# A change to a kernel

A Trainium2 kernel in raw Bass. Each change is traced through the code before it is run; then its result is given, and at the end why.

## The inputs

The reference program's inputs, by name, type and shape:

~~~text
L0_attn_x: float32 [1, 2048, 128]
L0_attn_Wqkv: float32 [128, 384]
L0_attn_bqkv: float32 [384]
L0_attn_Wout: float32 [128, 128]
L0_attn_bout: float32 [128]
L0_ffn_fast_b: float32 [16, 16]
L0_ffn_w_fc: float32 [512, 128]
L0_ffn_w_proj: float32 [128, 512]
L0_ffn_u: float32 [512, 16]
L0_ffn_v: float32 [16, 128]
L0_ffn_gate: float32 []
L1_attn_Wq: float32 [128, 128]
L1_attn_Wk: float32 [128, 128]
L1_attn_Wv: float32 [128, 128]
L1_attn_Wo: float32 [128, 128]
L1_ffn_wq: float32 [128, 128]
L1_ffn_wk: float32 [128, 128]
L1_ffn_wv: float32 [128, 128]
L1_ffn_wo: float32 [128, 128]
L1_ffn_w_router: float32 [128, 8]
L1_ffn_wg: float32 [8, 128, 384]
L1_ffn_wu: float32 [8, 128, 384]
L1_ffn_wd: float32 [8, 384, 128]
L1_ffn_g1: float32 [128]
L1_ffn_g2: float32 [128]
~~~

## The kernel

This version passes the check below. Parts that the changes do not touch are left out, as marked.

~~~python
from contextlib import ExitStack
import numpy as np
import concourse.bass as bass
from concourse import mybir
P = 128
S = 2048
T = S // P
H, D = 16, 8
HQ = 4
NQ = H // HQ
CH = 512
NC = S // CH
TC = CH // P
E = 8
HID = 384
HC = HID // P
F0 = 512
RANK = 16
STACK = 8 * D
KROWS = 96
Q_PARTS = (0, 1, 2, 0, 1, 2, 0, 1)
K_PARTS = (0, 0, 0, 1, 1, 1, 2, 2)
SM_SCALE = float(1.0 / np.sqrt(D))
F32 = mybir.dt.float32
BF16 = mybir.dt.bfloat16
ALU = mybir.AluOpType
ACT = mybir.ActivationFunctionType
AX = mybir.AxisListType
PAIR_OF_ONES = float(np.array([0x3F803F80], np.uint32).view(np.float32)[0])
FLOOR = -3.0e38
MASKED = -1.0e30
GROUPS = [(c, t) for c in range(NC) for t in range(TC * (c + 1))]
NG = len(GROUPS)
DIAG = [k for k, (c, t) in enumerate(GROUPS) if t >= TC * c]
LAST = [max(k for k, (c, t) in enumerate(GROUPS) if c == cc) for cc in range(NC)]
ALONE, PAIRED = 6, 3
RING = 4
def first_pass_order():
    order, late = [], []
    for cq in range(NC):
        for n, (g, i, kc) in enumerate((g, i, kc) for g in range(HQ) for i in range(TC) for kc in range(cq + 1)):
            if n == 4:
                order += late
            order.append(("max", cq, g, i, kc))
        late = [("turn", cq)]
    return order + late
UNITS = first_pass_order()
NU = len(UNITS)
LEAD = 45
RATE = 6
def first_pass_steps():
    steps = [[] for _ in range(NG)]
    for u in range(LEAD, NU - 1):
        steps[(u - LEAD) // RATE].append((0, u))
    k = (NU - 2 - LEAD) // RATE + 1
    steps[k].append((0, NU - 1))
    left = NG - 1 - k
    for u in range(LEAD):
        steps[k + 1 + u * left // LEAD].append((1, u))
    return steps
STEPS = first_pass_steps()
STAGED = 16 * (len(Q_PARTS) + len(K_PARTS) + 1)
assert NG % RING == 0
def first_bank(u, alone):
    return u % (ALONE if alone else PAIRED)
def first_free(u):
    return u + 1 + (1 if u < NU % PAIRED else 0)
class Chain:
    def __init__(self, eng, sem):
        self.eng, self.sem, self.n = eng, sem, 0
    def then(self, ins):
        self.n += 1
        ins.then_inc(self.sem, 1)
        self.eng.wait_ge(self.sem, self.n)
class Core:
    def __init__(self, nc, ctx):
        self.nc, self.ctx = nc, ctx
    def sb(self, name, shape, dt=F32):
        return self.ctx.enter_context(self.nc.sbuf_tensor(name, shape, dt))
    def sem(self, name):
        return self.ctx.enter_context(self.nc.semaphore(name))
    def dram(self, name, shape, dt):
        return self.nc.dram_tensor(name, shape, dt, kind="Internal").ap()
def fresh(eng, value, most):
    if value is None or isinstance(value, int):
        return value
    with eng.register() as reg:
        eng.reg_mov(reg, value)
        return eng.snap(reg, min_val=0, max_val=most)
def wait_apart(eng, sem, value, ticks):
    eng.wait_ge(sem, value)
    eng.sem_inc(ticks, 1)
def load(nc, core, tag, pairs):
    landed = core.sem(f"{tag}_landed")
    with nc.Block() as block:
        @block.sync
        def _(sp):
            for dst, src in pairs[0::2]:
                sp.dma_start(dst, src).then_inc(landed, 16)
            sp.wait_ge(landed, 16 * len(pairs))
        @block.scalar
        def _(act):
            for dst, src in pairs[1::2]:
                act.dma_start(dst, src).then_inc(landed, 16)
def constants(nc, core, c):
    made = core.sem("const_made")
    with nc.Block() as block:
        @block.gpsimd
        def _(pool):
            ch = Chain(pool, made)
            for name, word in (("qs", 0.0), ("ks", PAIR_OF_ONES)):
                ch.then(pool.memset(c[name][STACK:KROWS].rearrange("p a h t -> p (a h t)").bitcast(F32), word))
            ch.then(pool.memset(c["ident"][:], 0.0))
            ch.then(pool.memset(c["identb"][:], 0.0))
            ch.then(pool.memset(c["future"][:], 0.0))
            ch.then(pool.affine_select(out=c["ident"][:], in_=c["ident"][:], compare_op=ALU.not_equal, fill=1.0,
                                       base=0, pattern=[[-1, P]], channel_multiplier=1))
            ch.then(pool.affine_select(out=c["identb"][:], in_=c["identb"][:], compare_op=ALU.not_equal, fill=1.0,
                                       base=0, pattern=[[-1, P]], channel_multiplier=1))
            ch.then(pool.affine_select(out=c["future"][:], in_=c["future"][:], compare_op=ALU.is_ge, fill=MASKED,
                                       base=0, pattern=[[-1, P]], channel_multiplier=1))
def norm_transpose(nc, core, ps, ident, tag, src, tok, cols, rms_gain=None, eps=1e-5):
    st = core.sb(f"{tag}_st", [P, T, 6])
    mv = core.sb(f"{tag}_mv", [P, T, 2])
    var = core.sb(f"{tag}_var", [P, T])
    root = core.sb(f"{tag}_root", [P, T])
    rstd = core.sb(f"{tag}_rstd", [P, T])
    chain = core.sem(f"{tag}_chain")
    var_ready, root_ready = core.sem(f"{tag}_var"), core.sem(f"{tag}_root")
    tok_ready, transposed, moved = core.sem(f"{tag}_tok"), core.sem(f"{tag}_tr"), core.sem(f"{tag}_moved")
    with nc.Block() as block:
        @block.vector
        def _(dve):
            ch = Chain(dve, chain)
            for t in range(T):
                last = dve.bn_stats(st[:, t, :], src[:, t, :])
            ch.then(last)
            for t in range(T):
                last = dve.bn_aggr(mv[:, t, :], st[:, t, :])
            ch.then(last)
            if rms_gain is None:
                dve.tensor_scalar(var[:], mv[:, :, 1], eps, None, ALU.add).then_inc(var_ready, 1)
            else:
                ch.then(dve.tensor_tensor(var[:], mv[:, :, 0], mv[:, :, 0], ALU.mult))
                dve.scalar_tensor_tensor(out=var[:], in0=mv[:, :, 1], scalar=eps, in1=var[:],
                                         op0=ALU.add, op1=ALU.add).then_inc(var_ready, 1)
            dve.wait_ge(root_ready, 1)
            ch.then(dve.reciprocal(rstd[:], root[:]))
            for t in range(T):
                if rms_gain is None:
                    dve.tensor_scalar(tok[:, t, :], src[:, t, :], mv[:, t, 0:1], rstd[:, t:t + 1],
                                      ALU.subtract, ALU.mult).then_inc(tok_ready, 1)
                else:
                    dve.scalar_tensor_tensor(out=tok[:, t, :], in0=src[:, t, :], scalar=rstd[:, t:t + 1],
                                             in1=rms_gain[:], op0=ALU.mult, op1=ALU.mult).then_inc(tok_ready, 1)
        @block.scalar
        def _(act):
            act.wait_ge(var_ready, 1)
            act.activation(root[:], var[:], ACT.Sqrt).then_inc(root_ready, 1)
            for n in range(NC):
                act.wait_ge(transposed, n + 1)
                act.copy(cols[:, n * CH:(n + 1) * CH], ps[:, n, :]).then_inc(moved, 1)
        @block.tensor
        def _(pe):
            for t in range(T):
                pe.wait_ge(tok_ready, t + 1)
                ins = pe.transpose(ps[:, t // TC, (t % TC) * P:(t % TC + 1) * P], tok[:, t, :], ident[:])
                if t % TC == TC - 1:
                    ins.then_inc(transposed, 1)
def split_parts(dve, ch, src, parts, rest):
    ch.then(dve.tensor_copy(parts[:, 0, :], src))
    ch.then(dve.tensor_tensor(rest, src, parts[:, 0, :], ALU.subtract))
    ch.then(dve.tensor_copy(parts[:, 1, :], rest))
    ch.then(dve.tensor_tensor(rest, rest, parts[:, 1, :], ALU.subtract))
    return dve.tensor_copy(parts[:, 2, :], rest)
def project_values(pe, ps, cols, wv, ready, free, v):
    for n in range(NC):
        for i in range(TC):
            t = n * TC + i
            ins = pe.matmul(ps[:, 4 + n, i * P:(i + 1) * P], cols[:, t * P:(t + 1) * P], wv, start=True, stop=True)
        ins.then_inc(ready, 1)
def qkv_plain(nc, core, ps, tag, cols, wqkv, bias, bias_v, values, parts_dram):
    flat = core.sb(f"{tag}_qk", [P, 2, S])
    rest = core.sb(f"{tag}_rest", [P, S])
    parts = core.sb(f"{tag}_parts", [P, 2, 3, S], BF16)
    biask = core.sb(f"{tag}_biask", [P, 1])
    mm, moved, chain = core.sem(f"{tag}_mm"), core.sem(f"{tag}_moved"), core.sem(f"{tag}_chain")
    vmm, kb, split, stored = core.sem(f"{tag}_vmm"), core.sem(f"{tag}_kb"), core.sem(f"{tag}_split"), core.sem(f"{tag}_stored")
    with nc.Block() as block:
        @block.tensor
        def _(pe):
            for x in range(2):
                for n in range(NC):
                    if x:
                        pe.wait_ge(moved, n + 1)
                    pe.matmul(ps[:, n, :], wqkv[:, x * P:(x + 1) * P], cols[:, n * CH:(n + 1) * CH],
                              start=True, stop=True).then_inc(mm, 1)
            project_values(pe, ps, cols, wqkv[:, 2 * P:3 * P], vmm, None, None)
        @block.scalar
        def _(act):
            act.wait_ge(kb, 1)
            for x in range(2):
                for n in range(NC):
                    act.wait_ge(mm, x * NC + n + 1)
                    act.activation(flat[:, x, n * CH:(n + 1) * CH], ps[:, n, :], ACT.Identity,
                                   bias=(biask[:] if x else bias[:, 0:1]),
                                   scale=(SM_SCALE if x else 1.0)).then_inc(moved, 1)
        @block.vector
        def _(dve):
            ch = Chain(dve, chain)
            dve.tensor_scalar(biask[:], bias[:, 1:2], SM_SCALE, None, ALU.mult).then_inc(kb, 1)
            for x in range(2):
                dve.wait_ge(moved, NC * (x + 1))
                split_parts(dve, ch, flat[:, x, :], parts[:, x], rest[:]).then_inc(split, 1)
            for n in range(NC):
                dve.wait_ge(vmm, n + 1)
                dve.tensor_tensor(values[:, n * TC:(n + 1) * TC, :],
                                  ps[:, 4 + n, :].rearrange("p (a b) -> p a b", a=TC),
                                  bias_v[:].rearrange("p (o b) -> p o b", o=1).to_broadcast([P, TC, P]), ALU.add)
        @block.sync
        def _(sp):
            for x in range(2):
                sp.wait_ge(split, x + 1)
                sp.dma_start(parts_dram[x].rearrange("a p t -> p a t"), parts[:, x]).then_inc(stored, 16)
            sp.wait_ge(stored, 32)
def qkv_rope(nc, core, ps, tag, cols, wq, wqr, wk, wkr, wv, cos, sin, values, finish, k_scale, parts_dram=None,
             out=None):
    flat = out if out is not None else core.sb(f"{tag}_qk", [P, 2, S])
    turn = core.sb(f"{tag}_turn", [P, S])
    mm, used, chain = core.sem(f"{tag}_mm"), core.sem(f"{tag}_used"), core.sem(f"{tag}_chain")
    vmm, split, stored = core.sem(f"{tag}_vmm"), core.sem(f"{tag}_split"), core.sem(f"{tag}_stored")
    vmoved = core.sem(f"{tag}_vmoved")
    parts = core.sb(f"{tag}_parts", [P, 2, 3, S], BF16) if parts_dram is not None else None
    with nc.Block() as block:
        @block.tensor
        def _(pe):
            for x, (w, wr) in enumerate(((wq, wqr), (wk, wkr))):
                for n in range(NC):
                    u = x * NC + n
                    if u >= 2:
                        pe.wait_ge(used, 2 * (u - 1))
                    for y, ww in enumerate((w, wr)):
                        ins = pe.matmul(ps[:, 2 * (u % 2) + y, :], ww, cols[:, n * CH:(n + 1) * CH],
                                        start=True, stop=True)
                    ins.then_inc(mm, 1)
            project_values(pe, ps, cols, wv, vmm, None, None)
        @block.vector
        def _(dve):
            ch = Chain(dve, chain)
            for x in range(2):
                s = k_scale if x else 1.0
                for n in range(NC):
                    u = x * NC + n
                    sl = slice(n * CH, (n + 1) * CH)
                    dve.wait_ge(mm, u + 1)
                    dve.scalar_tensor_tensor(out=flat[:, x, sl], in0=ps[:, 2 * (u % 2), :], scalar=s,
                                             in1=cos[:, sl], op0=ALU.mult, op1=ALU.mult).then_inc(used, 1)
                    dve.scalar_tensor_tensor(out=turn[:, sl], in0=ps[:, 2 * (u % 2) + 1, :], scalar=s,
                                             in1=sin[:, sl], op0=ALU.mult, op1=ALU.mult).then_inc(used, 1)
                dve.wait_ge(used, 2 * NC * (x + 1))
                ch.then(dve.tensor_tensor(flat[:, x, :], flat[:, x, :], turn[:], ALU.add))
                if finish == "relu":
                    ch.then(dve.tensor_scalar(flat[:, x, :], flat[:, x, :], 0.0, None, ALU.max))
                else:
                    split_parts(dve, ch, flat[:, x, :], parts[:, x], turn[:]).then_inc(split, 1)
                    dve.wait_ge(split, x + 1)
        @block.scalar
        def _(act):
            for n in range(NC):
                act.wait_ge(vmm, n + 1)
                act.copy(values[:, n * TC:(n + 1) * TC, :],
                         ps[:, 4 + n, :].rearrange("p (a b) -> p a b", a=TC)).then_inc(vmoved, 1)
        if parts_dram is not None:
            @block.sync
            def _(sp):
                for x in range(2):
                    sp.wait_ge(split, x + 1)
                    sp.dma_start(parts_dram[x].rearrange("a p t -> p a t"), parts[:, x]).then_inc(stored, 16)
                sp.wait_ge(stored, 32)
def attention(nc, core, ps, tag, parts_dram, values, c, ctxu, scratch):
    qs, ks = c["qs"], c["ks"]
    probs = core.sb(f"{tag}_probs", [P, RING, HQ, CH])
    vq = core.sb(f"{tag}_vq", [P, T, HQ, 32])
    RC = HQ * TC
    part_max = core.sb(f"{tag}_pmax", [P, NC, RC, NC])
    neg_max = core.sb(f"{tag}_nmax", [P, NC, RC])
    max_parts = core.sb(f"{tag}_mparts", [P, NC, 2, RC], BF16)
    max_rows = core.sb(f"{tag}_mrows", [2 * RC, NC, P], BF16)
    dens = core.sb(f"{tag}_dens", [P, HQ * S // P])
    rdens = core.sb(f"{tag}_rdens", [P, HQ * S // P])
    rrows = core.sb(f"{tag}_rrows", [P, S])
    nothing = core.sb(f"{tag}_nothing", [P, 8])
    qs2 = qs[:].rearrange("p a h t -> p (a h t)")
    ks2 = ks[:].rearrange("p a h t -> p (a h t)")
    ctx2 = ctxu[:].rearrange("p a t -> p (a t)")
    QB = HQ * S
    max_dram, den_dram, rden_dram = scratch
    prepared, ticks, ticks_pool = core.sem(f"{tag}_prepared"), core.sem(f"{tag}_ticks"), core.sem(f"{tag}_ticks_pool")
    with nc.Block() as block:
        @block.vector
        def _(dve):
            dve.memset(part_max[:], FLOOR)
            dve.memset(ctxu[:, 0, :], 1.0)
            dve.memset(vq[:], 0.0).then_inc(prepared, 1)
            dve.wait_ge(prepared, 1)
            dve.memset(vq[:, :, :, D:D + 1], 1.0)
    staged = core.sem(f"{tag}_staged")
    v_placed = core.sem(f"{tag}_v_placed")
    a_scored = core.sem(f"{tag}_a_scored")
    a_free = core.sem(f"{tag}_a_free")
    neg_ready = core.sem(f"{tag}_neg_ready")
    chain = core.sem(f"{tag}_chain")
    rows_ready = core.sem(f"{tag}_rows_ready")
    max_stored = core.sem(f"{tag}_max_stored")
    max_loaded = core.sem(f"{tag}_max_loaded")
    b_scored = core.sem(f"{tag}_b_scored")
    exped = core.sem(f"{tag}_exped")
    masked = core.sem(f"{tag}_masked")
    pv_done = core.sem(f"{tag}_pv_done")
    ctx_moved = core.sem(f"{tag}_ctx_moved")
    den_out, den_in = core.sem(f"{tag}_den_out"), core.sem(f"{tag}_den_in")
    rden_made, rden_out = core.sem(f"{tag}_rden_made"), core.sem(f"{tag}_rden_out")
    rden_in, scaled = core.sem(f"{tag}_rden_in"), core.sem(f"{tag}_scaled")
    B0, O0 = 3, 7
    with nc.Block() as block:
        @block.sync
        def _(sp):
            def stage(j, buf):
                for x, (stack, which) in enumerate(((qs2, Q_PARTS), (ks2, K_PARTS))):
                    for r, part in enumerate(which):
                        sp.dma_start(
                            stack[r * D:(r + 1) * D, bass.ds(buf * QB, QB)].rearrange("d (h t) -> d h t", h=HQ),
                            parts_dram[x, part, bass.ds(j * HQ * D, HQ * D), :].rearrange("(h d) t -> d h t", h=HQ)
                        ).then_inc(staged, 16)
                sp.dma_start(qs2[STACK:STACK + 2, bass.ds(buf * QB, QB)],
                             qs2[STACK + 2:STACK + 4, bass.ds(buf * QB, QB)]).then_inc(staged, 16)
            def maxima(j, buf, cq):
                sp.wait_ge(rows_ready, j * NC + cq + 1)
                sp.dma_start(max_dram[bass.ds(j, 1), cq].rearrange("o r q -> (o r) q"),
                             max_rows[:, cq, :]).then_inc(max_stored, 16)
                sp.wait_ge(max_stored, j * 16 * NC + 16 * (NC + cq + 1))
                sp.dma_start(qs[STACK:STACK + 2, bass.ds(buf, 1), :, cq * CH:(cq + 1) * CH],
                             max_dram[bass.ds(j, 1), cq].rearrange("o (a g i) q -> a o g (i q)", a=2, g=HQ)
                             ).then_inc(max_loaded, 16)
            def normalise(j):
                sp.wait_ge(ctx_moved, j * NC + 1)
                sp.dma_start(den_dram[bass.ds(j, 1)].rearrange("o g t -> (o g) t"),
                             ctx2[D:P:32, bass.ds(j * S, S)]).then_inc(den_out, 16)
                sp.wait_ge(den_out, j * 16 + 16)
                sp.dma_start(dens[:], den_dram[bass.ds(j, 1)].rearrange("o g (a b) -> (o g a) b", b=HQ * S // P)
                             ).then_inc(den_in, 16)
                sp.wait_ge(rden_made, j + 1)
                sp.dma_start(rden_dram[bass.ds(j, 1)].rearrange("o g (a b) -> (o g a) b", b=HQ * S // P),
                             rdens[:]).then_inc(rden_out, 16)
                sp.wait_ge(rden_out, j * 16 + 16)
                sp.wait_ge(scaled, j + 1)
                for g in range(HQ):
                    sp.dma_start(rrows[32 * g:32 * g + 32, :],
                                 rden_dram[bass.ds(j, 1), g, :].to_broadcast([32, S])).then_inc(rden_in, 16)
            def body(j, ahead):
                maxima(j, j % 2, 1)
                if ahead:
                    sp.wait_ge(pv_done, j * NG + RING)
                    stage(j + 1, (j + 1) % 2)
                normalise(j)
                maxima(j, j % 2, 2)
                maxima(j, j % 2, 3)
                if ahead:
                    maxima(j + 1, (j + 1) % 2, 0)
            stage(0, 0)
            maxima(0, 0, 0)
            with sp.Fori(0, NQ - 1) as j:
                body(j, True)
            body(NQ - 1, False)
            normalise(NQ)
        @block.tensor
        def _(pe):
            def first_unit(j, buf, u, alone):
                kind, cq = UNITS[u][:2]
                bank = first_bank(u, alone)
                if alone:
                    if u >= ALONE:
                        pe.wait_ge(a_free, u - ALONE + 1 + PAIRED)
                elif kind == "turn":
                    wait_apart(pe, a_free, j * NU + first_free(u), ticks)
                else:
                    pe.wait_ge(a_free, j * NU + first_free(u))
                if kind == "turn":
                    wait_apart(pe, neg_ready, j * NC + cq + 1, ticks)
                    pe.transpose(ps[0:2 * RC, bank, 0:P // 2].bitcast(BF16),
                                 max_parts[:, cq].rearrange("p a r -> p (a r)"), c["identb"][:]).then_inc(a_scored, 1)
                    return
                _, _, g, i, kc = UNITS[u]
                diagonal = kc == cq
                w = P * (i + 1) if diagonal else CH
                ins = pe.matmul(ps[:, bank, 0:w], qs2[0:KROWS, bass.ds(buf * QB + g * S + cq * CH + i * P, P)],
                                ks2[0:KROWS, bass.ds(buf * QB + g * S + kc * CH, w)], start=True, stop=not diagonal)
                if diagonal:
                    ins = pe.matmul(ps[:, bank, w - P:w], c["identb"][:], c["future"][:], start=False, stop=True)
                ins.then_inc(a_scored, 1)
            def scores(j, buf, k, heads):
                cq, t = GROUPS[k]
                skip = max(0, t - TC * cq) * P
                for g in heads:
                    pe.wait_ge(exped, j * HQ * NG + HQ * k + g + 1)
                    pe.matmul(ps[:, B0 + g, skip:CH], ks2[0:KROWS, bass.ds(buf * QB + g * S + t * P, P)],
                              qs2[0:KROWS, bass.ds(buf * QB + g * S + cq * CH + skip, CH - skip)],
                              start=True, stop=True).then_inc(b_scored, 1)
            def product(j, k):
                cq, t = GROUPS[k]
                skip = max(0, t - TC * cq) * P
                pe.wait_ge(exped, j * HQ * NG + HQ * k + 2 * HQ)
                if k in DIAG:
                    pe.wait_ge(masked, j * len(DIAG) + DIAG.index(k) + 1)
                if t == 0:
                    pe.wait_ge(ctx_moved, j * NC + cq + 1)
                for g in range(HQ):
                    ins = pe.matmul(ps[32 * g:32 * g + 32, O0, skip:CH], vq[:, t, g, :],
                                    probs[:, k % RING, g, skip:CH], start=(t == 0), stop=(k == LAST[cq]),
                                    skip_group_check=True)
                ins.then_inc(pv_done, 1)
            def first_pass_alone():
                pe.wait_ge(staged, STAGED)
                for u in range(LEAD):
                    first_unit(0, 0, u, True)
                pe.wait_ge(a_free, LEAD + PAIRED)
            def both_passes(j, bufb, bufa, ahead):
                pe.wait_ge(v_placed, j + 1)
                entered = False
                for k in range(NG):
                    bufb, bufa = fresh(pe, bufb, 1), fresh(pe, bufa, 1)
                    share = [(n, u) for n, u in STEPS[k] if ahead or not n]
                    def some(n):
                        for on, u in share[:n]:
                            first_unit(j + on, bufa if on else bufb, u, False)
                        del share[:n]
                    if share and share[0][0] and not entered:
                        pe.wait_ge(staged, (j + 2) * STAGED)
                        entered = True
                    if GROUPS[k][1] == 0:
                        pe.wait_ge(max_loaded, j * 16 * NC + 16 * (GROUPS[k][0] + 1))
                    for heads in ((0,), (1,), (2,), (3,)):
                        some(1)
                        scores(j, bufb, k, heads)
                    some(1)
                    if k:
                        product(j, k - 1)
                    some(len(share))
                product(j, NG - 1)
            first_pass_alone()
            with pe.Fori(0, NQ - 1) as j:
                both_passes(j, j % 2, (j + 1) % 2, True)
            both_passes(NQ - 1, (NQ - 1) % 2, None, False)
        @block.scalar
        def _(act):
            def body(j):
                for k, (cq, t) in enumerate(GROUPS):
                    skip = max(0, t - TC * cq) * P
                    act.wait_ge(pv_done, j * NG + k + 1)
                    for g in range(HQ):
                        act.wait_ge(b_scored, j * HQ * NG + HQ * k + g + 1)
                        act.activation(probs[:, k % RING, g, skip:CH], ps[:, B0 + g, skip:CH],
                                       ACT.Exp).then_inc(exped, 1)
            with act.Fori(0, NQ) as j:
                body(j)
        @block.gpsimd
        def _(pool):
            def mask(j, n):
                k = DIAG[n]
                cq, t = GROUPS[k]
                skip = (t - TC * cq) * P
                tri = probs[:, k % RING, :, skip:skip + P]
                wait_apart(pool, exped, j * HQ * NG + HQ * k + 2 * HQ, ticks_pool)
                pool.affine_select(out=tri, in_=tri, compare_op=ALU.is_ge, fill=0.0, base=0,
                                   pattern=[[0, HQ], [1, P]], channel_multiplier=-1).then_inc(masked, 1)
            def scale(j):
                pool.wait_ge(rden_in, j * 64 + 64)
                ctx = ctx2[:, bass.ds(j * S, S)]
                pool.tensor_tensor(ctx, ctx, rrows[:], ALU.mult).then_inc(scaled, 1)
            pool.memset(nothing[:, 0:1], 0.0).then_inc(scaled, 1)
            with pool.Fori(0, NQ) as j:
                for n in range(len(DIAG)):
                    mask(j, n)
                    if n == 3 * TC - 1:
                        scale(j)
            scale(NQ)
        @block.vector
        def _(dve):
            def place_values(j):
                dve.tensor_copy(vq[:, :, :, 0:D],
                                values[:].rearrange("p t (q d) -> p q t d", d=HQ * D)[:, bass.ds(j, 1)]
                                .rearrange("p o t (h d) -> p (o t) h d", h=HQ)).then_inc(v_placed, 1)
            def first_unit(j, alone, u):
                kind, cq = UNITS[u][:2]
                bank = first_bank(u, alone)
                dve.wait_ge(a_scored, j * NU + u + 1)
                if kind == "turn":
                    dve.wait_ge(max_stored, j * 16 * NC + 16 * (cq + 1))
                    dve.tensor_copy(max_rows[:, cq, :], ps[0:2 * RC, bank, 0:P // 2].bitcast(BF16)
                                    ).then_inc(rows_ready, 1)
                    dve.wait_ge(rows_ready, j * NC + cq + 1)
                    dve.memset(nothing[:, 1:2], 0.0).then_inc(a_free, 1)
                    return
                _, _, g, i, kc = UNITS[u]
                w = P * (i + 1) if kc == cq else CH
                dve.tensor_reduce(part_max[:, cq, g * TC + i, kc:kc + 1], ps[:, bank, 0:w], AX.X,
                                  ALU.max).then_inc(a_free, 1)
                if (g, i, kc) == (HQ - 1, TC - 1, cq):
                    dve.wait_ge(a_free, j * NU + u + 1 + PAIRED)
                    dve.tensor_reduce(neg_max[:, cq, :], part_max[:, cq], AX.X, ALU.max, negate=True
                                      ).then_inc(chain, 1)
                    dve.wait_ge(chain, j * 2 * NC + 2 * cq + 1)
                    dve.tensor_copy(max_parts[:, cq, 0, :], neg_max[:, cq, :]).then_inc(chain, 1)
                    dve.wait_ge(chain, j * 2 * NC + 2 * cq + 2)
                    dve.tensor_tensor(max_parts[:, cq, 1, :], neg_max[:, cq, :], max_parts[:, cq, 0, :],
                                      ALU.subtract).then_inc(neg_ready, 1)
            def move_context(j, cq):
                dve.wait_ge(pv_done, j * NG + LAST[cq] + 1 + RING)
                dve.tensor_copy(ctx2[:, bass.ds(j * S + S + cq * CH, CH)], ps[:, O0, :]
                                ).then_inc(ctx_moved, 1)
            def reciprocals(j):
                dve.wait_ge(den_in, j * 16 + 16)
                dve.reciprocal(rdens[:], dens[:]).then_inc(rden_made, 1)
            def body(j, ahead):
                for k in range(NG):
                    for cq in range(NC - 1):
                        if k == LAST[cq] + 2:
                            move_context(j, cq)
                    if k == 3:
                        reciprocals(j)
                    for n, u in STEPS[k]:
                        if ahead or not n:
                            first_unit(j + n, False, u)
                move_context(j, NC - 1)
            dve.memset(nothing[:, 2:3], 0.0).then_inc(a_free, PAIRED)
            dve.memset(nothing[:, 3:4], 0.0).then_inc(exped, HQ)
            dve.memset(nothing[:, 4:5], 0.0).then_inc(pv_done, RING)
            dve.memset(nothing[:, 5:6], 0.0).then_inc(ctx_moved, 1)
            dve.memset(nothing[:, 6:7], 0.0).then_inc(max_stored, 16 * NC)
            place_values(0)
            for u in range(LEAD):
                first_unit(0, True, u)
            with dve.Fori(0, NQ - 1) as j:
                body(j, True)
                place_values(j + 1)
            body(NQ - 1, False)
            reciprocals(NQ)
def project_context(nc, core, ps, tag, ctxu, wo, base, out):
    done, chain = core.sem(f"{tag}_done"), core.sem(f"{tag}_read")
    with nc.Block() as block:
        @block.tensor
        def _(pe):
            for n in range(NC):
                for i in range(TC):
                    t = n * TC + i
                    for q in range(NQ):
                        ins = pe.matmul(ps[:, n, i * P:(i + 1) * P], ctxu[:, 1 + q, t * P:(t + 1) * P], wo[:, q, :],
                                        start=(q == 0), stop=(q == NQ - 1))
                ins.then_inc(done, 1)
        @block.vector
        def _(dve):
            for n in range(NC):
                dve.wait_ge(done, n + 1)
                sl = slice(n * TC, (n + 1) * TC)
                dve.tensor_tensor(out[:, sl, :], ps[:, n, :].rearrange("p (a b) -> p a b", a=TC), base[:, sl, :],
                                  ALU.add).then_inc(chain, 1)
def ffn0_weights(nc, core, ps, ident, w_fc, w_proj, fbT, v, uT, gate, fcT, projT):
    G = F0 // P
    sums = core.sb("f0_sums", [P, G + 1])
    scale = core.sb("f0_scale", [P, G + 1])
    half = core.sb("f0_half", [P, 2, G + 1])
    tern = core.sb("f0_tern", [P, 2, F0])
    low = core.sb("f0_low", [P, 2, F0])
    m1 = core.sb("f0_m1", [RANK, P])
    chain, made, small = core.sem("f0_chain"), core.sem("f0_made"), core.sem("f0_small")
    turned, m1_moved, lowrank = core.sem("f0_turned"), core.sem("f0_m1_moved"), core.sem("f0_lowrank")
    wide = [w_fc[:].rearrange("p a b -> p (a b)"), w_proj[:]]
    with nc.Block() as block:
        @block.vector
        def _(dve):
            ch = Chain(dve, chain)
            ch.then(dve.tensor_reduce(sums[:, 0:G], w_fc[:], AX.X, ALU.add, apply_absolute_value=True))
            ch.then(dve.tensor_reduce(sums[:, G:G + 1], w_proj[:], AX.X, ALU.add, apply_absolute_value=True))
            ch.then(dve.tensor_scalar(scale[:, 0:G], sums[:, 0:G], 1.0 / P, 1e-5, ALU.mult, ALU.max))
            ch.then(dve.tensor_scalar(scale[:, G:], sums[:, G:], 1.0 / F0, 1e-5, ALU.mult, ALU.max))
            ch.then(dve.tensor_scalar(half[:, 0, :], scale[:], 0.5, None, ALU.mult))
            ch.then(dve.tensor_scalar(half[:, 1, :], scale[:], -0.5, None, ALU.mult))
            for x in range(2):
                for g in range(G):
                    s = g if x == 0 else G
                    sl = slice(g * P, (g + 1) * P)
                    w = wide[x][:, sl]
                    ch.then(dve.tensor_scalar(tern[:, x, sl], w, half[:, 0, s:s + 1], None, ALU.is_gt))
                    ch.then(dve.tensor_scalar(low[:, x, sl], w, half[:, 1, s:s + 1], None, ALU.is_lt))
                    ch.then(dve.tensor_tensor(tern[:, x, sl], tern[:, x, sl], low[:, x, sl], ALU.subtract))
                    ch.then(dve.tensor_tensor(tern[:, x, sl], tern[:, x, sl], w, ALU.subtract))
                    ch.then(dve.tensor_tensor(tern[:, x, sl], tern[:, x, sl], w, ALU.add))
                    dve.tensor_scalar(tern[:, x, sl], tern[:, x, sl], scale[:, s:s + 1], None,
                                      ALU.mult).then_inc(made, 1)
            dve.wait_ge(small, 1)
            dve.tensor_copy(m1[:], ps[0:RANK, 2, 0:P]).then_inc(m1_moved, 1)
            dve.wait_ge(turned, 1)
            dve.tensor_copy(projT[:].rearrange("p a b -> p (a b)"), ps[:, 1, :])
            ch.then(dve.tensor_copy(fcT[:], ps[:, 0, :]))
            dve.wait_ge(lowrank, 1)
            ch.then(dve.scalar_tensor_tensor(out=fcT[:], in0=ps[:, 3, :], scalar=gate[:, 0:1], in1=fcT[:],
                                             op0=ALU.mult, op1=ALU.add))
        @block.tensor
        def _(pe):
            pe.matmul(ps[0:RANK, 2, 0:P], fbT[:], v[:], start=True, stop=True).then_inc(small, 1)
            for x in range(2):
                for g in range(G):
                    pe.wait_ge(made, x * G + g + 1)
                    ins = pe.transpose(ps[:, x, g * P:(g + 1) * P], tern[:, x, g * P:(g + 1) * P], ident[:])
            ins.then_inc(turned, 1)
            pe.wait_ge(m1_moved, 1)
            pe.matmul(ps[:, 3, :], m1[:], uT[:], start=True, stop=True).then_inc(lowrank, 1)
def ffn0(nc, core, ps, cols, fcT, projT, acc):
    G = F0 // P
    relu = core.sb("ffn0_relu", [P, 2, G, CH])
    up, relued, squared, down, added = (core.sem(f"ffn0_{n}") for n in ("up", "relued", "squared", "down", "added"))
    with nc.Block() as block:
        @block.tensor
        def _(pe):
            for n in range(NC + 1):
                if n < NC:
                    for g in range(G):
                        if n:
                            pe.wait_ge(relued, (n - 1) * G + g + 1)
                        pe.matmul(ps[:, g, :], fcT[:, g * P:(g + 1) * P], cols[:, n * CH:(n + 1) * CH],
                                  start=True, stop=True).then_inc(up, 1)
                if n:
# ... lines 633 to 642 left out
        def _(act):
            for n in range(NC):
                if n >= 2:
                    act.wait_ge(down, n - 1)
                for g in range(G):
                    act.wait_ge(up, n * G + g + 1)
                    act.activation(relu[:, n % 2, g, :], ps[:, g, :], ACT.Relu).then_inc(relued, 1)
        @block.vector
        def _(dve):
            for n in range(NC + 1):
                if n < NC:
                    dve.wait_ge(relued, (n + 1) * G)
                    dve.tensor_tensor(relu[:, n % 2], relu[:, n % 2], relu[:, n % 2], ALU.mult).then_inc(squared, 1)
                if n:
                    m = n - 1
                    sl = slice(m * TC, (m + 1) * TC)
                    dve.wait_ge(down, n)
                    dve.tensor_tensor(acc[:, sl, :], ps[:, 4 + m % 2, :].rearrange("p (a b) -> p a b", a=TC),
                                      acc[:, sl, :], ALU.add).then_inc(added, 1)
def linear_attention(nc, core, ps, ident, qk, values, wo, blocks, acc):
# ... lines 663 to 672 left out
    with nc.Block() as block:
        @block.tensor
        def _(pe):
# ... lines 676 to 687 left out
            for n in range(NC):
                if n >= 1:
                    pe.wait_ge(normed, n)
                pe.matmul(ps[:, 6, :], kden[:], qk[:, 0, n * CH:(n + 1) * CH], start=True, stop=True)
                pe.matmul(ps[:, 7, :], vk[:], qk[:, 0, n * CH:(n + 1) * CH], start=True, stop=True).then_inc(applied, 1)
            for n in range(NC):
                pe.wait_ge(normed, n + 1)
# ... lines 695 to 699 left out
        def _(act):
            for n in range(NC):
                act.wait_ge(turned, n + 1)
                act.copy(ktok[:, n * TC:(n + 1) * TC, :],
                         ps[:, n, :].rearrange("p (a b) -> p a b", a=TC)).then_inc(moved, 1)
        @block.vector
        def _(dve):
# ... lines 707 to 712 left out
            for n in range(NC):
                sl = slice(n * CH, (n + 1) * CH)
                dve.wait_ge(applied, n + 1)
                ch.then(dve.tensor_scalar(den[:, sl], ps[:, 6, :], 1e-6, None, ALU.add))
# ... lines 717 to 723 left out
def route(nc, core, ps, cols, w_router, order, combine):
    shape = [P, T, E]
    logits, left, pick, first, second, ex = (core.sb(f"rt_{n}", shape) for n in
                                             ("logits", "left", "pick", "first", "second", "ex"))
    best = core.sb("rt_best", [P, T])
    rank = core.sb("rt_rank", [P, T])
# ... lines 730 to 732 left out
    def wide(x):
        return x[:].rearrange("p (t o) -> p t o", o=1).to_broadcast(shape)
    with nc.Block() as block:
        @block.tensor
        def _(pe):
            for t in range(T):
                ins = pe.matmul(ps[:, 0, t * E:(t + 1) * E], cols[:, t * P:(t + 1) * P], w_router[:], start=True, stop=True)
            ins.then_inc(scored, 1)
        @block.vector
        def _(dve):
            ch = Chain(dve, chain)
            def one_hot(values, top, out):
                ch.then(dve.tensor_reduce(top[:], values[:], AX.X, ALU.max))
                ch.then(dve.tensor_tensor(pick[:], values[:], wide(top), ALU.is_equal))
                ch.then(dve.tensor_tensor(pick[:], pick[:], order[:], ALU.mult))
                ch.then(dve.tensor_reduce(rank[:], pick[:], AX.X, ALU.max))
                ch.then(dve.tensor_tensor(out[:], order[:], wide(rank), ALU.is_equal))
            dve.wait_ge(scored, 1)
            ch.then(dve.tensor_copy(logits[:], ps[:, 0, 0:T * E].rearrange("p (t e) -> p t e", e=E)))
            one_hot(logits, best, first)
            ch.then(dve.scalar_tensor_tensor(out=left[:], in0=first[:], scalar=FLOOR, in1=logits[:],
                                             op0=ALU.mult, op1=ALU.add))
            one_hot(left, best2, second)
            dve.tensor_tensor(ex[:], logits[:], wide(best), ALU.subtract).then_inc(shifted, 1)
            ch.then(dve.tensor_tensor(first[:], first[:], second[:], ALU.add))
# ... lines 758 to 763 left out
        def _(act):
            act.wait_ge(shifted, 1)
            act.activation(ex[:], ex[:], ACT.Exp).then_inc(exped, 1)
def experts(nc, core, ps, cols, wg, wu, wd, combine, acc):
    silu = core.sb("moe_silu", [P, 2, CH])
    act_ = core.sb("moe_act", [P, 2, HC, CH])
    names = ("gu", "silued", "mixed", "down", "added")
    gu, silued, mixed, down, added = (core.sem(f"moe_{n}") for n in names)
    W_UNIT = NC * HC
# ... lines 773 to 777 left out
    with nc.Block() as block:
        def weights(b):
            return wcur[:, b, 0:HID], wcur[:, b, HID:2 * HID], wcur[:, b, 2 * HID:]
        @block.tensor
        def _(pe):
            def expert(e, half):
                wgn, wun, _ = weights(half)
                pe.wait_ge(w_placed[half], e * 24 + 48)
                for n in range(NC):
                    for h in range(HC):
                        u = half * W_UNIT + n * HC + h
                        b = 2 * (u % 2)
                        pe.wait_ge(mixed, e * W_UNIT + u + 1)
                        pe.matmul(ps[:, b, :], wgn[:, h * P:(h + 1) * P], cols[:, n * CH:(n + 1) * CH],
                                  start=True, stop=True)
                        pe.matmul(ps[:, b + 1, :], wun[:, h * P:(h + 1) * P], cols[:, n * CH:(n + 1) * CH],
                                  start=True, stop=True).then_inc(gu, 1)
                    if n:
                        down_product(e, half, n - 1)
                down_product(e, half, NC - 1)
            def down_product(e, half, n):
                d = half * NC + n
                pe.wait_ge(mixed, e * W_UNIT + (d + 1) * HC + 2)
                pe.wait_ge(added, e * NC + d + 1)
                _, _, wdn = weights(half)
                for i in range(TC):
                    for h in range(HC):
                        ins = pe.matmul(ps[:, 4 + n % 2, i * P:(i + 1) * P], act_[:, n % 2, h, i * P:(i + 1) * P],
                                        wdn[:, h * P:(h + 1) * P], start=(h == 0), stop=(h == HC - 1))
                ins.then_inc(down, 1)
# ... lines 808 to 812 left out
        def _(sp):
            with sp.Fori(0, E // 2) as pair:
                e = pair * 2
                for half in range(2):
                    sp.wait_ge(down, e * NC + NC * (half + 1))
                    wgn, wun, wdn = weights(half)
                    one = bass.ds(e + half, 1)
                    sp.dma_start(wgn, wg[one].rearrange("o d h -> (o d) h")).then_inc(w_placed[half], 16)
                    sp.dma_start(wun, wu[one].rearrange("o d h -> (o d) h")).then_inc(w_placed[half], 16)
                    sp.dma_start(wdn.rearrange("p (c d) -> p c d", c=HC),
                                 wd[one].rearrange("o (c p) d -> p (o c) d", p=P)).then_inc(w_placed[half], 16)
        @block.scalar
        def _(act):
            with act.Fori(0, E // 2) as pair:
                e = pair * 2
                for u in range(2 * W_UNIT):
                    act.wait_ge(gu, e * W_UNIT + u + 1)
                    act.wait_ge(mixed, e * W_UNIT + u + 1)
                    act.activation(silu[:, u % 2, :], ps[:, 2 * (u % 2), :], ACT.Silu).then_inc(silued, 1)
        @block.vector
        def _(dve):
            def add(e, half, n):
                d = half * NC + n
                dve.wait_ge(down, e * NC + d + 1 + 2 * NC)
                for i in range(TC):
                    t = n * TC + i
                    ins = dve.scalar_tensor_tensor(out=acc[:, t, :], in0=ps[:, 4 + n % 2, i * P:(i + 1) * P],
                                                   scalar=combine2[:, bass.ds(e * T + half * T + t, 1)],
                                                   in1=acc[:, t, :], op0=ALU.mult, op1=ALU.add)
                ins.then_inc(added, 1)
# ... lines 843 to 862 left out
def build(nc, a, out):
    with ExitStack() as outer:
        core = Core(nc, outer)
        ps = outer.enter_context(nc.psum_tensor("psum", [P, 8, CH], F32))
# ... lines 867 to 877 left out
        def tokens(ap):
            return ap.rearrange("(t p) d -> p t d", p=P)
        def quad_rows(wo, dst):
            return [(dst[32 * g:32 * g + D, :, :], wo.rearrange("(q g d) n -> g d q n", q=NQ, g=HQ)[g])
                    for g in range(HQ)]
        def zero(tag, tensors):
            z = core.sem(f"{tag}_zero")
            with nc.Block() as block:
                @block.vector
                def _(dve):
                    for t in tensors:
                        dve.memset(t[:], 0.0).then_inc(z, 1)
# ... lines 890 to 915 left out
                    def _(dve):
                        for t in range(T):
                            dve.tensor_tensor(x[:, t, :], x[:, t, :], bout[:], ALU.add).then_inc(b, 1)
# ... lines 919 to 965 left out
                def _(dve):
                    dve.tensor_tensor(x[:], x[:], hid[:], ALU.add).then_inc(s, 1)
# ... lines 968 to 972 left out
                def _(sp):
                    sp.dma_start(tokens(out), x[:]).then_inc(stored, 16)
                    sp.wait_ge(stored, 16)
def shape_tables():
    t = np.arange(S, dtype=np.float32)
    f = (1.0 / 10000.0 ** (np.arange(0, D, 2, dtype=np.float32) / D)).astype(np.float32)
    ang = np.einsum("i,j->ij", t, f)
    cos, sin = np.cos(ang).T, np.sin(ang).T
    head = np.arange(P) % D
    sign_pairs = np.where(head % 2, 1.0, -1.0)[:, None].astype(np.float32)
    sign_halves = np.where(head >= D // 2, 1.0, -1.0)[:, None].astype(np.float32)
    return {"cos_pairs": cos[head // 2], "sin_pairs": sin[head // 2] * sign_pairs,
            "cos_halves": cos[head % (D // 2)], "sin_halves": sin[head % (D // 2)] * sign_halves,
            "blocks": (np.arange(P)[:, None] // D == np.arange(P)[None] // D).astype(np.float32),
            "order": np.tile(E - np.arange(E, dtype=np.float32), (T, 1))}
def kernel(**inputs):
# ... lines 989 to 1008 left out
    for name, arr in arrays.items():
        arr = np.ascontiguousarray(arr)
        feed[f"in_{name}"] = arr
        aps[name] = nc.dram_tensor(f"in_{name}", arr.shape, mybir.dt.from_np(arr.dtype), kind="ExternalInput").ap()
    out = nc.dram_tensor("out", (S, P), F32, kind="ExternalOutput").ap()
    build(nc, aps, out)
    r = _run(nc, [feed], core_ids=[0])
    return r.results[0]["out"].reshape(1, S, P)
~~~

## The check

Each version is built for the chip and then run in the instruction-level simulator with its race detector on. The run must end, and the outputs must be finite and agree with the reference within bounds. A version can fail by a data race, a semaphore race, a deadlock, NaN or inf, wrong values, a read of memory that it has not written, or a refusal by the build. The simulator fills memory that was never written with NaN and refuses most reads of bytes that still belong to an earlier tile.

## Change 1, to the kernel above

~~~diff
--- before.py
+++ after.py
@@ -46,17 +46,37 @@
     return order + late
 UNITS = first_pass_order()
 NU = len(UNITS)
-LEAD = 45
-RATE = 6
+LEAD = 60
+RATIO = 5.6
+READ = 58
+def unit_columns(u):
+    if UNITS[u][0] == "turn":
+        return P + READ
+    _, cq, _, i, kc = UNITS[u]
+    return (P * (i + 1) if kc == cq else CH) + READ
+def group_columns(k):
+    cq, t = GROUPS[k]
+    return CH - max(0, t - TC * cq) * P
 def first_pass_steps():
-    steps = [[] for _ in range(NG)]
+    steps, owed, k = [[] for _ in range(NG)], 0.0, 0
     for u in range(LEAD, NU - 1):
-        steps[(u - LEAD) // RATE].append((0, u))
-    k = (NU - 2 - LEAD) // RATE + 1
+        while owed >= RATIO * group_columns(k):
+            owed -= RATIO * group_columns(k)
+            k += 1
+        steps[k].append((0, u))
+        owed += unit_columns(u)
+    k += 1
     steps[k].append((0, NU - 1))
-    left = NG - 1 - k
+    k += 1
+    total = sum(unit_columns(u) for u in range(LEAD))
+    left = sum(group_columns(n) for n in range(k, NG - 1))
+    done, passed = 0.0, group_columns(k)
     for u in range(LEAD):
-        steps[k + 1 + u * left // LEAD].append((1, u))
+        while done > total * passed / left and k < NG - 2:
+            k += 1
+            passed += group_columns(k)
+        steps[k].append((1, u))
+        done += unit_columns(u)
     return steps
 STEPS = first_pass_steps()
 STAGED = 16 * (len(Q_PARTS) + len(K_PARTS) + 1)
@@ -312,7 +332,7 @@
     chain = core.sem(f"{tag}_chain")
     rows_ready = core.sem(f"{tag}_rows_ready")
     max_stored = core.sem(f"{tag}_max_stored")
-    max_loaded = core.sem(f"{tag}_max_loaded")
+    max_loaded = [core.sem(f"{tag}_max_loaded{n}") for n in range(2)]
     b_scored = core.sem(f"{tag}_b_scored")
     exped = core.sem(f"{tag}_exped")
     masked = core.sem(f"{tag}_masked")
@@ -341,7 +361,7 @@
                 sp.wait_ge(max_stored, j * 16 * NC + 16 * (NC + cq + 1))
                 sp.dma_start(qs[STACK:STACK + 2, bass.ds(buf, 1), :, cq * CH:(cq + 1) * CH],
                              max_dram[bass.ds(j, 1), cq].rearrange("o (a g i) q -> a o g (i q)", a=2, g=HQ)
-                             ).then_inc(max_loaded, 16)
+                             ).then_inc(max_loaded[cq % 2], 16)
             def normalise(j):
                 sp.wait_ge(ctx_moved, j * NC + 1)
                 sp.dma_start(den_dram[bass.ds(j, 1)].rearrange("o g t -> (o g) t"),
@@ -437,8 +457,9 @@
                     if share and share[0][0] and not entered:
                         pe.wait_ge(staged, (j + 2) * STAGED)
                         entered = True
-                    if GROUPS[k][1] == 0:
-                        pe.wait_ge(max_loaded, j * 16 * NC + 16 * (GROUPS[k][0] + 1))
+                    cq, t = GROUPS[k]
+                    if t == 0:
+                        pe.wait_ge(max_loaded[cq % 2], j * 8 * NC + 16 * (cq // 2 + 1))
                     for heads in ((0,), (1,), (2,), (3,)):
                         some(1)
                         scores(j, bufb, k, heads)
~~~

### Trace

1. Hunks in order.
 - Constants: LEAD goes from 45 to 60, RATE goes away, and RATIO, READ, `unit_columns` and `group_columns` arrive. `first_pass_steps` now spreads units by column cost. This moves units and turns across steps k, touching PSUM banks 0..5 and `a_free`, `a_scored`, `neg_ready`, `rows_ready`, `max_stored`.
 - `max_loaded` becomes two semaphores.
 - `maxima` increments `max_loaded[cq % 2]`.
 - `both_passes` waits `max_loaded[cq % 2]` for `j * 8 * NC + 16 * (cq // 2 + 1)`.

2. Unit numbering. Chunk 0 is u0..15. Chunk 1 is u16..19 and u21..48 with turn 0 at 20. Chunk 2 is u49..52 and u54..97 with turn 1 at 53. Chunk 3 is u98..101 and u103..162 with turn 2 at 102. Turn 3 is 163, so NU = 164. With LEAD 60, turns 0 and 1 both lie in the lead; before, only turn 0 did.

3. Steps for current-group units. Group columns are 512, 384, 256, 128 for k0..3; 512 for k4..8, then 384, 256, 128; 512 for k12..20, then 384, 256, 128; 512 for k24..36, then 384, 256, 128. Times 5.6, the capacity is 7168 through k3, 18636.8 through k7, 21504 through k8, 48742.4 through k19, 51609.6 through k20 and 53760 through k21. Units 60..97 cost 1140 + 3*6072 = 19356. Turn 2 follows four more units costing 1896, so 21252 puts it at k = 8. All of 60..162 costs 19356 + 186 + 33408 = 52950; u162 starts at 52380, so k = 21. Turn 3 is at k = 22 and the ahead units start at k = 23.

4. Steps for ahead units. The total is 6048 + 15168 + 372 + 4932 = 26520. `left` over k23..38 is 128 + 6144 + 1152 = 7424. The ratio is 3.572 per column. u0 and u1 fall at k23 and u2 at k24. Turn 0 has done = 7688, above 5944 (k26) and under 7773, so k27. Turn 1 has done = 23298, above 3.572*6272 = 22404 (k35) and under 24234, so k36. u59 has done = 25950, so k38. All 60 are placed before k39, and no index leaves the list.

5. Can PE wait for a load whose turn comes later in its own stream? Second-pass waits are at k = 0, 4, 12, 24 for chunks 0..3. Turns 0 and 1 are already issued in the lead, turn 2 at 8 is before 12, and turn 3 at 22 is before 24. Each wait follows its turn.

6. SP side of a possible cycle. `body` is `maxima(j,1)`, stage, `normalise`, maxima 2, maxima 3, then `maxima(j+1,0)`. `normalise(j)` needs `rden_made`, which DVE makes at k = 3. DVE there waits `den_in`, for which SP needs turn 1 of j (already done), `pv_done >= j*NG+RING` (all products of j-1, finished) and `ctx_moved >= j*NC+1` (the move that ends the previous body). `scaled >= j+1` comes from Pool's previous iteration. PE at k23 waits `staged >= (j+2)*STAGED`, and stage(j+1) sits before `normalise(j)`. No loop closes.

7. DVE against PE. `move_context` runs at k = 5, 13, 25 and needs a product PE issues at k = 4, 12, 24. PE units up to that step need `a_free`, and turns also `neg_ready`, from units DVE has passed; the `staged` wait at k = 23 is step 6's. The product that waits `ctx_moved` for one of these moves is at PE step 5, 13, 25, after its first five unit slots, while DVE moves at the start of that step. The number of units per step does not enter.

8. Does the bank handover hold at LEAD 60? Alone, u waits `a_free >= u-2`; with the initial 3, that means units up to u-6 are read, matching u%6. At the end `a_free >= 63` means all 60 are read, so score banks 3..6 are free and u60 takes bank 0. Paired, u waits u+1, meaning up to u-3 is read. Across groups 164%3 = 2: the next u0 (bank 0, last used by u162) waits 164+2, i.e. 163 units done, covering u162. The next u1 (bank 1, last user 163) waits 164+3, i.e. 164 done. Covered, with no bank conflict.

9. Turn 1 early: is `max_rows[:, 1]` overwritten while its store reads it? DVE waits `max_stored >= j*64+32`. For j=0 the initial 64 meets it. For group 1 the value is 96, i.e. 64 plus stores (0,0) and (0,1), and SP waits each store before issuing the next, so the count belongs to them. `max_parts[:, 1]` is rewritten only after DVE saw the previous turn's `a_scored`. `chain` values j*8+3 and +4 keep order, since ahead chunks follow chunk 3 of j.

10. Does the early load (j,1) write what PE reads? It writes rows STACK..STACK+1, columns 512..1023 of buffer j%2. Its `rows_ready` follows every chunk-1 first-pass read. Units 54..59 read chunk-2 query columns, and scores for chunk 0 read chunk-0 columns. The staging DMA of those rows preceded PE's `staged` wait, hence the turn, hence the load. Stage(j+1) touches the other buffer. All disjoint or ordered.

11. Can two loads in flight feed one semaphore? The Trainium skill (DMA: why the increment is 16) warns that a later DMA's engine completions can satisfy the wait for an earlier one. Loads (j,0) and (j,1) can now overlap, but use separate semaphores. On semaphore 0: load (j,2) needs turn 2 at k8, after PE's k0 wait; load (j+1,0) needs turn 0 at k27, after the k12 wait. On semaphore 1: load (j,3) needs turn 3 at k22, after the k4 wait; load (j+1,1) needs turn 1 at k36, after the k24 wait. Every pair is separated by PE's wait.

12. Values. Each semaphore gains 32 per group, and j*8*NC = 32j. j=0: 16, 16, 32, 32. j=1: 48, 48, 64, 64. j=3 last: 128 on both. They match the increments. The final group drops n = 1 entries on PE and DVE alike, and its turn 1 was done in group 2.

13. Names and operands. `cq, t` are locals of `both_passes`; helpers bind their own. No new engine operand or tile appears. One semaphore is added per attention call; the allocation lifetime in `build` is partly left out, and the printed counts show no approach to the limit.

14. Weighing. No fault was met. The riskiest new access is load (j+1,1), issued early and sharing semaphore 1 with load (j,3); it is closed by `pe.wait_ge(max_loaded[cq % 2], ...)` at k = 24, ahead of turn 1 at k = 36. The forecast is that the version passes.

Verdict before the run: it passes the check (chance of passing: 91 in 100).

### Result

The version passed the check.

## Why change 1 passed

A near version failed with a semaphore race:

~~~text
SemaphoreRace: PE (I-19021) waits for semaphore $139 a0_max_loaded >= 16, which can be met by SP (I-745) (incremented it to 16) and also by SP (I-780) (incremented it to 32): on hardware the wait may pass after either.
~~~

From that version to this one:

~~~diff
--- before.py
+++ after.py
@@ -333,5 +333,5 @@
     rows_ready = core.sem(f"{tag}_rows_ready")
     max_stored = core.sem(f"{tag}_max_stored")
-    max_loaded = core.sem(f"{tag}_max_loaded")
+    max_loaded = [core.sem(f"{tag}_max_loaded{n}") for n in range(2)]
     b_scored = core.sem(f"{tag}_b_scored")
     exped = core.sem(f"{tag}_exped")
@@ -362,5 +362,5 @@
                 sp.dma_start(qs[STACK:STACK + 2, bass.ds(buf, 1), :, cq * CH:(cq + 1) * CH],
                              max_dram[bass.ds(j, 1), cq].rearrange("o (a g i) q -> a o g (i q)", a=2, g=HQ)
-                             ).then_inc(max_loaded, 16)
+                             ).then_inc(max_loaded[cq % 2], 16)
             def normalise(j):
                 sp.wait_ge(ctx_moved, j * NC + 1)
@@ -458,6 +458,7 @@
                         pe.wait_ge(staged, (j + 2) * STAGED)
                         entered = True
-                    if GROUPS[k][1] == 0:
-                        pe.wait_ge(max_loaded, j * 16 * NC + 16 * (GROUPS[k][0] + 1))
+                    cq, t = GROUPS[k]
+                    if t == 0:
+                        pe.wait_ge(max_loaded[cq % 2], j * 8 * NC + 16 * (cq // 2 + 1))
                     for heads in ((0,), (1,), (2,), (3,)):
                         some(1)
~~~

The place that could break is PE's first wait for a maxima load. With `LEAD = 60`, turn 1 (u53) is issued in `first_pass_alone`, before PE waits at k = 0. SP never waits on `max_loaded`, so loads (0,0) and (0,1) can both be issued before that wait.

With one semaphore, the near version's message says `a0_max_loaded >= 16` can be met by SP (I-745) or by SP (I-780). These are likely those two loads. The message states the rule, and the Trainium skill's DMA page gives the mechanism: increments from two DMAs in flight can fill one count before the first has landed.

`.then_inc(max_loaded[cq % 2], 16)` and the matching wait split neighbouring loads. On each semaphore the next load then follows PE's wait for the previous one:
- (j,2): turn 2 at k = 8, after the wait at 0.
- (j,3): turn 3 at 22, after 4.
- (j+1,0): turn 0 at 27, after 12.
- (j+1,1): turn 1 at 36, after 24.

The targets `j * 8 * NC + 16 * (cq // 2 + 1)` match 32 per group on each.

In the earlier passing kernel, `LEAD = 45` and `RATE = 6` put u53 at step (53 - 45) // 6 = 1, after the k = 0 wait, so one semaphore sufficed there.

On a chip. No chip run of this version is shown, and a pass in the simulator leaves that open.

The trace in hindsight. The forecast was right. Step 11 decided it: it asked whether two loads in flight could feed one semaphore and closed the question with the parity split and the four cases in which PE's wait comes before the next turn on that semaphore, whose steps k come from steps 3 and 4. Recounted, 52950, 26520, 7424 and turns at k = 8, 22, 27 and 36 all hold. Step 14 named load (j+1,1) as riskiest, while the near run's message concerns the wait for 16, likely loads (0,0) and (0,1), which step 11 covers. The pass settles the cycle question of steps 5 to 7 and the bank handover of step 8 for the simulator only. Step 13's semaphore lifetime rested on left-out lines of `build`; the build accepted it.

To carry over. When a change moves producers earlier in a schedule, list for each completion semaphore which DMAs can now be outstanding before the consumer's wait, and check that the next increment on that semaphore is ordered after that wait or after the increments that the wait counts.
